# A change to a kernel

A Trainium2 kernel in raw Bass. Each change is traced through the code before it is run; then its result is given, and at the end why.

## The inputs

From the reference program:

~~~python
kernel_name = 'mk_dlrm_tower_d1_rec_r8_6b107f'
~~~

The reference program's inputs, by name, type and shape:

~~~text
r_dense_features: float32 [512, 128]
ids: int32 [512, 26]
tbl_0: float32 [125000, 128]
tbl_1: float32 [12500, 128]
tbl_2: float32 [1000, 128]
tbl_3: float32 [12500, 128]
tbl_4: float32 [1000, 128]
tbl_5: float32 [1250, 128]
tbl_6: float32 [1000, 128]
tbl_7: float32 [12500, 128]
tbl_8: float32 [1250, 128]
tbl_9: float32 [1250, 128]
tbl_10: float32 [12500, 128]
tbl_11: float32 [1250, 128]
tbl_12: float32 [1250, 128]
tbl_13: float32 [1000, 128]
tbl_14: float32 [1000, 128]
tbl_15: float32 [1250, 128]
tbl_16: float32 [1250, 128]
tbl_17: float32 [1000, 128]
tbl_18: float32 [1000, 128]
tbl_19: float32 [12500, 128]
tbl_20: float32 [1250, 128]
tbl_21: float32 [12500, 128]
tbl_22: float32 [12500, 128]
tbl_23: float32 [1000, 128]
tbl_24: float32 [1000, 128]
tbl_25: float32 [1250, 128]
W_top1: float32 [607, 512]
b_top1: float32 [512]
W_top2: float32 [512, 256]
b_top2: float32 [256]
W_top3: float32 [256, 1]
~~~

## The kernel

This version passes the check below.

~~~python
from contextlib import ExitStack
import numpy as np
import concourse.bass as bass
from concourse import mybir
F32 = mybir.dt.float32
F32R = mybir.dt.float32r
I32 = mybir.dt.int32
I16 = mybir.dt.int16
ALU = mybir.AluOpType
ACT = mybir.ActivationFunctionType
P = 128
BATCH, DIM, FIELDS = 512, 128, 26
TILES = BATCH // P
SLOTS = FIELDS + 1
HALF = (SLOTS - 1) // 2
ETS = SLOTS + 1
H1, H2 = 512, 256
ONEHOT = [2, 4, 6, 13, 14, 17, 18, 23, 24, 5, 8]
CHUNKS = [8, 8, 8, 8, 8, 8, 8, 8, 8, 10, 10]
NOH = len(ONEHOT)
CH_MAX = max(CHUNKS)
ROW_COLS = CH_MAX
GATHERED = [f for f in range(FIELDS) if f not in ONEHOT]
GROUP = [4, 4, 4, 3]
GROUPS = len(GROUP)
GROUP_AT = [sum(GROUP[:i]) for i in range(GROUPS + 1)]
DENSE_SLOT = 1
SET_SLOT = [0, 2, 4, 6, 8, 10]
GATHERED_SLOT = 12
assert GROUP_AT[-1] == len(GATHERED) and SLOTS % 2 == 1
RAWS = 3
SETS = [[0], [1, 2], [3, 4], [5, 6], [7, 8], [9, 10]]
SET_COUNT = len(SETS)
def unit_columns(u):
    n = [CHUNKS[j] for j in SETS[u // 2]]
    half, rest = min(n) // 2, (min(n) + max(n)) // 2
    cs = [*range(half), *range(min(n), rest)] if u % 2 == 0 else [*range(half, min(n)), *range(rest, max(n))]
    return [(c, s) for c in cs for s in range(len(n)) if c < n[s]]
UNITS = 2 * SET_COUNT
COLS = [unit_columns(u) for u in range(UNITS)]
COLS_MAX = max(len(q) for q in COLS)
MARKS = [[(c, [x for x, _ in q].index(c), [s for x, s in q if x == c][0], [x for x, _ in q].count(c))
          for c in sorted({x for x, _ in q})] for q in COLS]
TURN_BANKS = 3
PARTS = 8
ACT_MARKS = [1, 1, 0, 1, 1, 0, 1, 0, 1, 1, 1, 1]
ACT_AT = [3, 3, 3, 3, 3, 3, 3, 3, 3, 3, 4, 4]
def by_act(u, m):
    return ACT_AT[u] <= m < ACT_AT[u] + ACT_MARKS[u]
DVE_MARKS = [len(MARKS[u]) - ACT_MARKS[u] for u in range(UNITS)]
NEAR = SLOTS - HALF
ZCH = 3
ZF = SLOTS // ZCH
ZK = ZF * HALF
AHEAD = ZF + HALF
BLK = 32
QUADS = P // BLK
NT1, NT2 = H1 // P, H2 // P
def slot_fields():
    at = {DENSE_SLOT: 0}
    for slot, fields in zip(SET_SLOT, SETS):
        at.update({slot + s: 1 + ONEHOT[j] for s, j in enumerate(fields)})
    at.update({GATHERED_SLOT + k: 1 + f for k, f in enumerate(GATHERED)})
    return [at[slot] for slot in range(SLOTS)]
def w1_pair_rows():
    of = slot_fields()
    rows = []
    for f in range(SLOTS):
        for step in range(1, HALF + 1):
            a, b = sorted((of[f], of[(f + step) % SLOTS]))
            if a == 0:
                rows.append(DIM + b - 1)
            else:
                i, j = a - 1, b - 1
                rows.append(DIM + FIELDS + i * FIELDS - i * (i + 1) // 2 + j - i - 1)
    return rows
def dlrm_tower(nc, ids, ids_oh, dense_t, oh_tables, tables, w1_pairs, w1_dense, w2, w3, b1, b2, ident, rows, out):
    ctx = ExitStack()
    with ctx:
        def sb(name, shape, dt=F32):
            return ctx.enter_context(nc.sbuf_tensor(name, shape, dt))
        def psum(name, shape):
            return ctx.enter_context(nc.psum_tensor(name, shape, F32))
        def sem(name):
            return ctx.enter_context(nc.semaphore(name))
        ids_sb = sb("ids_sb", [P, TILES * FIELDS], I32)
        ids_bc = sb("ids_bc", [P, NOH, BATCH], I16)
        ident_sb = sb("ident_sb", [P, P])
        rows_sb = sb("rows_sb", [P, 2 * ROW_COLS + 1])
        raw = sb("raw", [P, RAWS, COLS_MAX * DIM])
        hi = sb("hi", [P, 2, COLS_MAX * DIM], F32R)
        lo = sb("lo", [P, 2, COLS_MAX * DIM], F32R)
        onehot = sb("onehot", [P, 2, COLS_MAX * BATCH], F32R)
        dist = sb("dist", [P, 2 * BATCH])
        vecs = sb("vecs", [P, BATCH, ETS])
        dense = sb("dense", [P, BATCH])
        got = sb("got", [P, TILES, len(GATHERED), DIM])
        zfull = sb("zfull", [P, SLOTS + HALF, BLK])
        pairs = sb("pairs", [P, SLOTS, HALF])
        zt = sb("zt", [ZK, ZCH, P])
        w1p_sb = sb("w1p_sb", [ZK, ZCH, H1])
        w1d_sb = sb("w1d_sb", [P, 2, H1])
        w2_sb = sb("w2_sb", [P, NT1, H2])
        w3_sb = sb("w3_sb", [P, NT2])
        b1_sb = sb("b1_sb", [P, NT1])
        b2_sb = sb("b2_sb", [P, NT2])
        h1 = sb("h1", [P, NT1, P])
        h2 = sb("h2", [P, NT2, BATCH])
        y_sb = sb("y_sb", [P, TILES])
        turn_ps = [psum(f"turn_ps{i}", [P, 512]) for i in range(TURN_BANKS)]
        gram_banks = psum("gram_ps", [P, 2, 512])
        gram_ps = gram_banks[:].rearrange("p s (b g) -> p (s b) g", g=BLK)
        zt_ps = psum("zt_ps", [P, 512])
        h1_banks = psum("h1_ps", [P, 2, 512])
        h1_ps = [h1_banks[:, i, :] for i in range(2)]
        set_banks = [gram_banks, h1_banks]
        h1_at = [h1_ps] * (TILES - 1) + [turn_ps[1:3]]
        h2_at = [[banks[m][:, 0:P] for m in range(NT2)] for banks in h1_at]
        y_ps = zt_ps[:, ZCH * P:ZCH * P + TILES]
        zt0_ps = turn_ps[0][0:ZK, 0:P]
        ids_in = sem("ids_in")
        rows_in = sem("rows_in")
        bc_in = [sem(f"bc_in{k}") for k in range(SET_COUNT)]
        table_in = [sem(f"table_in{u}") for u in range(UNITS)]
        table0_in = sem("table0_in")
        ident_in = sem("ident_in")
        dense_in = sem("dense_in")
        weights_in = sem("weights_in")
        dense_moved = sem("dense_moved")
        gathered = [[sem(f"gathered{t}_{i}") for i in range(GROUPS)] for t in range(TILES)]
        hi_ready = sem("hi_ready")
        lo_ready = sem("lo_ready")
        oh_dve = sem("oh_dve")
        dist_ready = sem("dist_ready")
        oh_act = sem("oh_act")
        looked_up = sem("looked_up")
        fixed_ready = sem("fixed_ready")
        turned = sem("turned")
        vecs_moved = sem("vecs_moved")
        gram_done = sem("gram_done")
        z_ready = sem("z_ready")
        near_ready = sem("near_ready")
        pairs_ready = sem("pairs_ready")
        zt_done = sem("zt_done")
        zt_ready = sem("zt_ready")
        zt0_ready = sem("zt0_ready")
        w1_summed = sem("w1_summed")
        h1_done = sem("h1_done")
        h1a_ready = sem("h1a_ready")
        h1b_ready = sem("h1b_ready")
        h2_done = sem("h2_done")
        h2_ready = sem("h2_ready")
        h2_far_ready = sem("h2_far_ready")
        y_done = sem("y_done")
        y_ready = sem("y_ready")
        out_done = sem("out_done")
        def walk(f0, f1):
            z = zfull[:]
            return bass.AP(z.tensor, z.offset + BLK + (BLK + 1) * f0, [z.ap[0], [BLK + 1, f1 - f0], [BLK, HALF]])
        def width(u):
            return len(COLS[u]) * DIM
        def dve_marks(u, m):
            return sum(DVE_MARKS[:u]) + sum(not by_act(u, i) for i in range(m))
        def act_marks(u, m):
            return sum(ACT_MARKS[:u]) + sum(by_act(u, i) for i in range(m))
        def mark_of(u, q):
            return [c for c, _, _, _ in MARKS[u]].index(COLS[u][q][0])
        def columns(u, m):
            c, q, s, n = MARKS[u][m]
            j = SETS[u // 2][s]
            there = onehot[:, u % 2, q * BATCH:(q + n) * BATCH].rearrange("p (n b) -> p n b", n=n)
            return there, ids_bc[:, j:j + n, :]
        block = ctx.enter_context(nc.Block())
        @block.sync
        def _(sp):
            half = width(0) // 2
            sp.dma_start(ids_bc[:, 0:len(SETS[0]), :], ids_oh[0:len(SETS[0])].rearrange("(o j) b -> o j b", o=1).to_broadcast(
                [P, len(SETS[0]), BATCH])).then_inc(bc_in[0], 16)
            sp.dma_start(raw[:, 0, 0:half], oh_tables[0][:, 0:half]).then_inc(table0_in, 16)
            sp.dma_start(raw[:, 0, half:width(0)], oh_tables[0][:, half:]).then_inc(table_in[0], 16)
            for u in range(1, UNITS):
                if u >= RAWS:
                    sp.wait_ge(lo_ready, u - RAWS + 1)
                sp.dma_start(raw[:, u % RAWS, 0:width(u)], oh_tables[u]).then_inc(table_in[u], 16)
                if u == 1:
                    sp.dma_start(ident_sb[:], ident).then_inc(ident_in, 16)
                if u % 2 == 1 and u < UNITS - 1:
                    k = u // 2 + 1
                    j, n = SETS[k][0], len(SETS[k])
                    sp.dma_start(ids_bc[:, j:j + n, :], ids_oh[j:j + n].rearrange("(o j) b -> o j b", o=1).to_broadcast(
                        [P, n, BATCH])).then_inc(bc_in[k], 16)
            sp.dma_start(dense[:], dense_t).then_inc(dense_in, 16)
            for there, here in ((w1p_sb, w1_pairs), (w1d_sb, w1_dense), (w2_sb, w2), (w3_sb, w3), (b1_sb, b1), (b2_sb, b2)):
                sp.dma_start(there[:], here).then_inc(weights_in, 16)
            sp.wait_ge(y_ready, 1)
            sp.dma_start(out, y_sb[:]).then_inc(out_done, 16)
            sp.wait_ge(out_done, 16)
        @block.gpsimd
        def _(pool):
            pool.wait_ge(ids_in, 16)
            for t in range(TILES):
                for i, k in ((i, k) for i in range(GROUPS) for k in range(GROUP_AT[i], GROUP_AT[i + 1])):
                    at = t * FIELDS + GATHERED[k]
                    nc.gpsimd.indirect_dma_start(
                        out=got[:, t, k, :], out_offset=None, in_=tables[k],
                        in_offset=bass.IndirectOffsetOnAxis(ap=ids_sb[:, at:at + 1], axis=0),
                    ).then_inc(gathered[t][i], 16)
        @block.scalar
        def _(act):
            half = width(0) // 2
            act.dma_start(rows_sb[:], rows).then_inc(rows_in, 16)
            act.dma_start(ids_sb[:], ids).then_inc(ids_in, 16)
            def split(u):
                if u >= 2:
                    act.wait_ge(looked_up, u - 1)
                if u == 0:
                    act.wait_ge(table0_in, 16)
                    nc.scalar.activation(hi[:, 0, 0:half], raw[:, 0, 0:half], ACT.Copy).then_inc(hi_ready, 1)
                    act.wait_ge(table_in[0], 16)
                    nc.scalar.activation(hi[:, 0, half:width(0)], raw[:, 0, half:width(0)], ACT.Copy).then_inc(hi_ready, 1)
                else:
                    act.wait_ge(table_in[u], 16)
                    nc.scalar.activation(hi[:, u % 2, 0:width(u)], raw[:, u % RAWS, 0:width(u)], ACT.Copy).then_inc(hi_ready, 1)
            def mark(u):
                act.wait_ge(rows_in, 16)
                act.wait_ge(bc_in[u // 2], 16)
                for m in range(ACT_AT[u], ACT_AT[u] + ACT_MARKS[u]):
                    c, _, _, fields = MARKS[u][m]
                    there, row_numbers = columns(u, m)
                    far = dist[:, 0:fields * BATCH].rearrange("p (n b) -> p n b", n=fields)
                    n = act_marks(u, m)
                    if n > 0:
                        act.wait_ge(oh_act, n)
                    nc.scalar.activation(far, row_numbers, ACT.Square, bias=rows_sb[:, ROW_COLS + c:ROW_COLS + c + 1]
                                         ).then_inc(dist_ready, 1)
                    act.wait_ge(dist_ready, n + 1)
                    nc.scalar.activation(there, far, ACT.Relu, bias=rows_sb[:, 2 * ROW_COLS:], scale=-1.0
                                         ).then_inc(oh_act, 1)
            def move_looked_up(k, b0=0, b1=BATCH):
                act.wait_ge(looked_up, 2 * k + 2)
                at, n = SET_SLOT[k], len(SETS[k])
                nc.scalar.activation(vecs[:, b0:b1, at:at + n], set_banks[k % 2][:, 0:n, b0:b1].rearrange("d s b -> d b s"),
                                     ACT.Copy).then_inc(fixed_ready, 1)
            def move_group(t, i):
                act.wait_ge(turned, GROUPS * t + i + 1)
                nc.scalar.activation(
                    vecs[:, t * P:(t + 1) * P, GATHERED_SLOT + GROUP_AT[i]:GATHERED_SLOT + GROUP_AT[i + 1]],
                    turn_ps[(GROUPS * t + i) % TURN_BANKS][:, 0:GROUP[i] * P].rearrange("d (s b) -> d b s", s=GROUP[i]),
                    ACT.Copy).then_inc(vecs_moved, 1)
            def relu_h1a(t):
                act.wait_ge(h1_done, 2 * t + 1)
                for n in range(NT1 // 2):
                    nc.scalar.activation(h1[:, n, :], h1_at[t][0][:, n * P:(n + 1) * P], ACT.Relu,
                                         bias=b1_sb[:, n:n + 1]).then_inc(h1a_ready, 1)
            def relu_h2(t):
                act.wait_ge(h2_done, NT2 * t + 1)
                nc.scalar.activation(h2[:, 0, t * P:(t + 1) * P], h2_at[t][0], ACT.Relu, bias=b2_sb[:, 0:1]).then_inc(h2_ready, 1)
            def near_pairs(t):
                act.wait_ge(z_ready, 2 * t + 1)
                if t > 0:
                    act.wait_ge(zt_done, t)
                nc.scalar.activation(pairs[:, 0:NEAR, :], walk(0, NEAR), ACT.Copy).then_inc(near_ready, 1)
            split(0)
            mark(0)
            split(1)
            mark(1)
            split(2)
            mark(2)
            move_looked_up(0)
            split(3)
            mark(3)
            move_group(0, 0)
            split(4)
            mark(4)
            move_looked_up(1)
            split(5)
            mark(5)
            move_group(0, 1)
            split(6)
            mark(6)
            move_looked_up(2)
            move_group(0, 2)
            split(7)
            mark(7)
            move_group(0, 3)
            split(8)
            mark(8)
            move_looked_up(3)
            split(9)
            mark(9)
            move_group(1, 0)
            split(10)
            mark(10)
            move_looked_up(4)
            move_group(1, 1)
            split(11)
            mark(11)
            move_group(1, 2)
            move_looked_up(5, 0, P)
            move_looked_up(5, P, BATCH)
            move_group(1, 3)
            act.wait_ge(weights_in, 6 * 16)
            move_group(2, 0)
            near_pairs(0)
            move_group(2, 1)
            relu_h1a(0)
            near_pairs(1)
            relu_h2(0)
            move_group(2, 2)
            move_group(2, 3)
            relu_h1a(1)
            move_group(3, 0)
            near_pairs(2)
            move_group(3, 1)
            relu_h2(1)
            move_group(3, 2)
            move_group(3, 3)
            relu_h1a(2)
            act.wait_ge(z_ready, 2 * (TILES - 1) + 1)
            act.wait_ge(zt_done, TILES - 1)
            nc.scalar.activation(pairs[:, 0:ZF, :], walk(0, ZF), ACT.Copy).then_inc(near_ready, 1)
            act.wait_ge(z_ready, 2 * (TILES - 1) + 2)
            nc.scalar.activation(pairs[:, ZF:NEAR, :], walk(ZF, NEAR), ACT.Copy).then_inc(near_ready, 1)
            act.wait_ge(zt_done, TILES)
            nc.scalar.activation(zt[:, 0, :], zt0_ps, ACT.Copy).then_inc(zt0_ready, 1)
            relu_h2(2)
            relu_h1a(TILES - 1)
            relu_h2(TILES - 1)
            act.wait_ge(y_done, 1)
            nc.scalar.activation(y_sb[:], y_ps, ACT.Copy).then_inc(y_ready, 1)
        @block.vector
        def _(dve):
            dve.wait_ge(rows_in, 16)
            for u in range(UNITS):
                if u % 2 == 0:
                    dve.wait_ge(bc_in[u // 2], 16)
                if u >= 2:
                    dve.wait_ge(looked_up, u - 1)
                for m, (c, _, _, _) in enumerate(MARKS[u]):
                    if by_act(u, m):
                        continue
                    there, row_numbers = columns(u, m)
                    nc.vector.tensor_scalar(there, row_numbers, rows_sb[:, c:c + 1], None, ALU.is_equal).then_inc(oh_dve, 1)
                dve.wait_ge(hi_ready, u + 2)
                nc.vector.tensor_tensor(lo[:, u % 2, 0:width(u)], raw[:, u % RAWS, 0:width(u)],
                                        hi[:, u % 2, 0:width(u)], ALU.subtract).then_inc(lo_ready, 1)
            dve.wait_ge(dense_in, 16)
            nc.vector.tensor_copy(vecs[:, :, DENSE_SLOT], dense[:]).then_inc(dense_moved, 1)
            dve.wait_ge(weights_in, 6 * 16)
            nc.vector.tensor_tensor(w1d_sb[:, 0, :], w1d_sb[:, 0, :], w1d_sb[:, 1, :], ALU.add).then_inc(w1_summed, 1)
            def pair_products(t):
                dve.wait_ge(gram_done, t + 1)
                if t > 0:
                    dve.wait_ge(near_ready, t)
                    dve.wait_ge(pairs_ready, t)
                nc.vector.transpose(zfull[:, 0:SLOTS, :], gram_ps[:, :, 0:SLOTS].rearrange("q b g -> q g b")
                                    ).then_inc(z_ready, 1)
                nc.vector.transpose(zfull[:, SLOTS:, :], gram_ps[:, :, 0:HALF].rearrange("q b g -> q g b")
                                    ).then_inc(z_ready, 1)
                dve.wait_ge(z_ready, 2 * t + 2)
                if t > 0:
                    dve.wait_ge(zt_done, t)
                nc.vector.tensor_copy(pairs[:, NEAR:, :], walk(NEAR, SLOTS)).then_inc(pairs_ready, 1)
            def zt_copy(t):
                dve.wait_ge(zt_done, t + 1)
                if t > 0:
                    dve.wait_ge(h1_done, 2 * t)
                nc.vector.tensor_copy(zt[:].rearrange("k c b -> k (c b)"), zt_ps[0:ZK, 0:ZCH * P]
                                      ).then_inc(zt_ready, 1)
            def relu_h1b(t):
                dve.wait_ge(h1_done, 2 * t + 2)
                if t > 0:
                    dve.wait_ge(h2_done, NT2 * t)
                for n in range(NT1 // 2, NT1):
                    m = n - NT1 // 2
                    nc.vector.tensor_scalar(h1[:, n, :], h1_at[t][1][:, m * P:(m + 1) * P], b1_sb[:, n:n + 1], 0.0,
                                            ALU.add, ALU.max).then_inc(h1b_ready, 1)
            def relu_h2_far(t):
                dve.wait_ge(h2_done, NT2 * t + 2)
                nc.vector.tensor_scalar(h2[:, 1, t * P:(t + 1) * P], h2_at[t][1], b2_sb[:, 1:2], 0.0, ALU.add, ALU.max
                                        ).then_inc(h2_far_ready, 1)
            pair_products(0)
            zt_copy(0)
            relu_h1b(0)
            pair_products(1)
            relu_h2_far(0)
            zt_copy(1)
            relu_h1b(1)
            pair_products(2)
            relu_h2_far(1)
            zt_copy(2)
            relu_h1b(2)
            dve.wait_ge(gram_done, TILES)
            dve.wait_ge(near_ready, TILES - 1)
            dve.wait_ge(pairs_ready, TILES - 1)
            for row, g0, g1 in ((0, 0, AHEAD), (AHEAD, AHEAD, SLOTS), (SLOTS, 0, HALF)):
                nc.vector.transpose(zfull[:, row:row + g1 - g0, :], gram_ps[:, :, g0:g1].rearrange("q b g -> q g b")
                                    ).then_inc(z_ready, 1)
            dve.wait_ge(z_ready, 2 * (TILES - 1) + 3)
            dve.wait_ge(zt_done, TILES - 1)
            nc.vector.tensor_copy(pairs[:, NEAR:, :], walk(NEAR, SLOTS)).then_inc(pairs_ready, 1)
            dve.wait_ge(zt_done, TILES + 1)
            dve.wait_ge(h1_done, 2 * (TILES - 1))
            nc.vector.tensor_copy(zt[:, 1:, :].rearrange("k c b -> k (c b)"), zt_ps[0:ZK, P:ZCH * P]).then_inc(zt_ready, 1)
            relu_h2_far(2)
            relu_h1b(TILES - 1)
            relu_h2_far(TILES - 1)
        @block.tensor
        def _(pe):
            def look_up(u):
                banks = set_banks[u // 2 % 2]
                if u >= 4 and u % 2 == 0:
                    pe.wait_ge(fixed_ready, u // 2 - 1)
                for q, (c, s) in enumerate(COLS[u]):
                    m = mark_of(u, q)
                    if by_act(u, m):
                        pe.wait_ge(oh_act, act_marks(u, m) + 1)
                    else:
                        pe.wait_ge(oh_dve, dve_marks(u, m) + 1)
                    if q == 0:
                        pe.wait_ge(hi_ready, u + 2 if u > 0 else 1)
                    if u == 0 and q == len(COLS[0]) // 2:
                        pe.wait_ge(hi_ready, 2)
                    nc.tensor.matmul(banks[:, s, :], hi[:, u % 2, q * DIM:(q + 1) * DIM],
                                     onehot[:, u % 2, q * BATCH:(q + 1) * BATCH], start=(c == 0), stop=False)
                pe.wait_ge(lo_ready, u + 1)
                for q, (c, s) in enumerate(COLS[u]):
                    last = nc.tensor.matmul(banks[:, s, :], lo[:, u % 2, q * DIM:(q + 1) * DIM],
                                            onehot[:, u % 2, q * BATCH:(q + 1) * BATCH], start=False,
                                            stop=(c == CHUNKS[SETS[u // 2][s]] - 1))
                last.then_inc(looked_up, 1)
            def turn_group(t, i):
                n = GROUPS * t + i
                pe.wait_ge(gathered[t][i], 16 * GROUP[i])
                if n >= TURN_BANKS:
                    pe.wait_ge(vecs_moved, n + 1 - TURN_BANKS)
                for k in range(GROUP[i]):
                    last = nc.tensor.transpose(turn_ps[n % TURN_BANKS][:, k * P:(k + 1) * P], got[:, t, GROUP_AT[i] + k, :],
                                               ident_sb[:])
                last.then_inc(turned, 1)
            def gram(t, part=0, parts=1):
                if part == 0:
                    pe.wait_ge(vecs_moved, GROUPS * t + GROUPS)
                    if t > 0:
                        pe.wait_ge(z_ready, 2 * t)
                for b in range(BLK * part // parts, BLK * (part + 1) // parts):
                    for j in range(QUADS):
                        v = vecs[:, t * P + BLK * j + b, 0:SLOTS]
                        last = nc.tensor.matmul(gram_ps[BLK * j:BLK * j + SLOTS, b, 0:SLOTS], v, v,
                                                start=True, stop=True)
                if part == parts - 1:
                    last.then_inc(gram_done, 1)
            def turn_pairs(t, c0=0):
                pe.wait_ge(near_ready, t + 1 if c0 == 0 else t + 2)
                for c in range(c0, ZCH):
                    if ZF * (c + 1) > NEAR >= ZF * c:
                        pe.wait_ge(pairs_ready, t + 1)
                    last = nc.tensor.transpose(zt_ps[0:ZK, c * P:(c + 1) * P],
                                               pairs[:, ZF * c:ZF * (c + 1), :].rearrange("b f s -> b (f s)"),
                                               ident_sb[:])
                last.then_inc(zt_done, 1)
            def layer1_dense(t, parts=range(NT1)):
                for n in parts:
                    bank, col = h1_at[t][n // 2], (n % 2) * P
                    nc.tensor.matmul(bank[:, col:col + P], w1d_sb[:, 0, n * P:(n + 1) * P], dense[:, t * P:(t + 1) * P],
                                     start=(n % 2 == 0), stop=False, skip_group_check=True)
            def layer1_pairs(t, parts=range(NT1), c0=0):
                pe.wait_ge(zt_ready, t + 1)
                for n in parts:
                    bank, col = h1_at[t][n // 2], (n % 2) * P
                    for c in range(c0, ZCH):
                        last = nc.tensor.matmul(bank[:, col:col + P], w1p_sb[:, c, n * P:(n + 1) * P], zt[:, c, :],
                                                start=False, stop=(c == ZCH - 1), skip_group_check=True)
                    if n % 2 == 1:
                        last.then_inc(h1_done, 1)
            def layer2(t):
                for m in range(NT2):
                    for n in range(NT1):
                        if m == 0 and n == 0:
                            pe.wait_ge(h1a_ready, NT1 // 2 * (t + 1))
                        if m == 0 and n >= NT1 // 2:
                            pe.wait_ge(h1b_ready, NT1 // 2 * t + n - NT1 // 2 + 1)
                        last = nc.tensor.matmul(h2_at[t][m], w2_sb[:, n, m * P:(m + 1) * P],
                                                h1[:, n, :], start=(n == 0), stop=(n == NT1 - 1))
                    last.then_inc(h2_done, 1)
            def layer3(t):
                for m in range(NT2):
                    pe.wait_ge(h2_far_ready if m else h2_ready, t + 1)
                    last = nc.tensor.matmul(y_ps[:, t:t + 1], h2[:, m, t * P:(t + 1) * P], w3_sb[:, m:m + 1],
                                            start=(m == 0), stop=(m == NT2 - 1))
                if t == TILES - 1:
                    last.then_inc(y_done, 1)
            look_up(0)
            look_up(1)
            look_up(2)
            pe.wait_ge(ident_in, 16)
            turn_group(0, 0)
            look_up(3)
            look_up(4)
            turn_group(0, 1)
            look_up(5)
            turn_group(0, 2)
            look_up(6)
            turn_group(0, 3)
            look_up(7)
            look_up(8)
            turn_group(1, 0)
            look_up(9)
            turn_group(1, 1)
            look_up(10)
            turn_group(1, 2)
            look_up(11)
            turn_group(1, 3)
            pe.wait_ge(fixed_ready, SET_COUNT)
            pe.wait_ge(dense_moved, 1)
            gram(0, 0, PARTS)
            pe.wait_ge(weights_in, 6 * 16)
            pe.wait_ge(w1_summed, 1)
            gram(0, 1, PARTS)
            pe.wait_ge(fixed_ready, SET_COUNT + 1)
            layer1_dense(0, [0])
            gram(0, 2, PARTS)
            gram(0, 3, PARTS)
            layer1_dense(0, [1])
            gram(0, 4, PARTS)
            gram(0, 5, PARTS)
            layer1_dense(0, [2])
            gram(0, 6, PARTS)
            layer1_dense(0, [3])
            gram(0, 7, PARTS)
            turn_group(2, 0)
            turn_group(2, 1)
            gram(1, 0, PARTS)
            gram(1, 1, PARTS)
            turn_pairs(0)
            gram(1, 2, PARTS)
            gram(1, 3, PARTS)
            layer1_pairs(0, [0])
            gram(1, 4, PARTS)
            layer1_pairs(0, [1])
            gram(1, 5, PARTS)
            layer1_pairs(0, [2])
            gram(1, 6, PARTS)
            layer1_pairs(0, [3])
            gram(1, 7, PARTS)
            layer2(0)
            turn_group(2, 2)
            turn_pairs(1)
            turn_group(2, 3)
            gram(2, 0, PARTS)
            gram(2, 1, PARTS)
            pe.wait_ge(h2_ready, 1)
            pe.wait_ge(h2_far_ready, 1)
            layer1_dense(1, [0])
            gram(2, 2, PARTS)
            layer1_dense(1, [1])
            gram(2, 3, PARTS)
            layer1_dense(1, [2])
            gram(2, 4, PARTS)
            layer1_dense(1, [3])
            gram(2, 5, PARTS)
            layer1_pairs(1, [0])
            gram(2, 6, PARTS)
            layer1_pairs(1, [1])
            gram(2, 7, PARTS)
            layer1_pairs(1, [2, 3])
            turn_group(3, 0)
            layer2(1)
            turn_group(3, 1)
            turn_pairs(2)
            pe.wait_ge(h2_ready, 2)
            pe.wait_ge(h2_far_ready, 2)
            layer1_dense(2)
            turn_group(3, 2)
            layer1_pairs(2)
            turn_group(3, 3)
            layer3(0)
            layer3(1)
            gram(3, 0, PARTS)
            gram(3, 1, PARTS)
            layer1_dense(3, [0])
            gram(3, 2, PARTS)
            gram(3, 3, PARTS)
            layer1_dense(3, [1])
            gram(3, 4, PARTS)
            gram(3, 5, PARTS)
            layer1_dense(3, [2])
            gram(3, 6, PARTS)
            layer1_dense(3, [3])
            gram(3, 7, PARTS)
            layer2(2)
            pe.wait_ge(near_ready, TILES)
            nc.tensor.transpose(zt0_ps, pairs[:, 0:ZF, :].rearrange("b f s -> b (f s)"), ident_sb[:]).then_inc(zt_done, 1)
            turn_pairs(TILES - 1, 1)
            pe.wait_ge(zt0_ready, 1)
            for n in range(NT1):
                bank, col = h1_at[TILES - 1][n // 2], (n % 2) * P
                nc.tensor.matmul(bank[:, col:col + P], w1p_sb[:, 0, n * P:(n + 1) * P], zt[:, 0, :],
                                 start=False, stop=False, skip_group_check=True)
            layer1_pairs(TILES - 1, c0=1)
            layer3(2)
            layer2(TILES - 1)
            layer3(TILES - 1)
def kernel(**inputs):
    import concourse.bacc as bacc
    from concourse.bass_utils import run_bass_kernel_spmd
    a = {k: np.asarray(v) for k, v in inputs.items()}
    ids = a["ids"]
    w1 = a["W_top1"]
    row_of = (np.arange(P)[:, None] + P * np.arange(CH_MAX)[None, :]).astype(np.float32)
    rows = np.concatenate([row_of, -row_of, np.ones((P, 1), np.float32)], axis=1)
    arrays = {
        "ids": ids.reshape(P, TILES * FIELDS),
        "ids_oh": np.concatenate([ids[:, f].reshape(P, TILES).T.reshape(BATCH) for f in ONEHOT]).reshape(NOH, BATCH).astype(np.int16),
        "dense_t": a["r_dense_features"].reshape(P, TILES, DIM).transpose(2, 1, 0).reshape(DIM, BATCH),
        "w1_pairs": w1[w1_pair_rows()].reshape(ZCH, ZK, H1).transpose(1, 0, 2),
        "w1_dense": np.stack([w1[:DIM], w1[-DIM:]], axis=1),
        "w2": a["W_top2"].reshape(NT1, P, H2).transpose(1, 0, 2),
        "w3": a["W_top3"].reshape(NT2, P).T,
        "b1": a["b_top1"].reshape(NT1, P).T,
        "b2": a["b_top2"].reshape(NT2, P).T,
        "ident": np.eye(P, dtype=np.float32),
        "rows": rows,
    }
    padded = [np.concatenate([a[f"tbl_{f}"], np.zeros((n * P - len(a[f"tbl_{f}"]), DIM), np.float32)])
              for f, n in zip(ONEHOT, CHUNKS)]
    for u in range(UNITS):
        arrays[f"oh_{u}"] = np.concatenate([padded[SETS[u // 2][s]][c * P:(c + 1) * P] for c, s in COLS[u]], axis=1)
    for f in GATHERED:
        arrays[f"tbl_{f}"] = a[f"tbl_{f}"]
    arrays = {k: np.ascontiguousarray(v) for k, v in arrays.items()}
    nc = bacc.Bacc("TRN2", target_bir_lowering=False, num_devices=1)
    d = {k: nc.dram_tensor(k, v.shape, mybir.dt.from_np(v.dtype), kind="ExternalInput").ap()
         for k, v in arrays.items()}
    y = nc.dram_tensor("y", (BATCH, 1), F32, kind="ExternalOutput").ap()
    dlrm_tower(nc, d["ids"], d["ids_oh"], d["dense_t"], [d[f"oh_{u}"] for u in range(UNITS)],
               [d[f"tbl_{f}"] for f in GATHERED], d["w1_pairs"], d["w1_dense"], d["w2"], d["w3"],
               d["b1"], d["b2"], d["ident"], d["rows"], y.rearrange("(p t) o -> p (t o)", t=TILES))
    r = run_bass_kernel_spmd(nc, [arrays], core_ids=[0])
    return r.results[0]["y"]
~~~

## The check

Each version is built for the chip and then run in the instruction-level simulator with its race detector on. The run must end, and the outputs must be finite and agree with the reference within bounds. A version can fail by a data race, a semaphore race, a deadlock, NaN or inf, wrong values, a read of memory that it has not written, or a refusal by the build. The simulator fills memory that was never written with NaN and refuses most reads of bytes that still belong to an earlier tile. The race detector takes semaphore waits and drains, with what follows from them, as order. Queue order serves between TensorE's matmuls and transposes, except in the row-tile case below; on another engine it does not order a compute instruction's write after an earlier compute instruction's read, whatever the distance. It also counts as data races, when nothing orders them, two engines on one PSUM bank and 32-partition quadrant, reads included; two matmuls from different row tiles of one tiling mode into one bank and quadrant; and two Pool instructions in which different Q7 cores both read or both write the same 16 partitions, the cores being counted from each operand's start partition. A wait on an engine's compute instruction covers its earlier compute instructions. Most reads of SBUF or PSUM bytes last written under another tensor's name are refused, padding included.

## Change 1, to the kernel above

~~~diff
--- before.py
+++ after.py
@@ -15,21 +15,21 @@
 HALF = (SLOTS - 1) // 2
 ETS = SLOTS + 1
 H1, H2 = 512, 256
-ONEHOT = [2, 4, 6, 13, 14, 17, 18, 23, 24, 5, 8]
-CHUNKS = [8, 8, 8, 8, 8, 8, 8, 8, 8, 10, 10]
+ONEHOT = [2, 4, 6, 13, 14, 17, 18, 23, 24, 5, 8, 9]
+CHUNKS = [8, 8, 8, 8, 8, 8, 8, 8, 8, 10, 10, 10]
 NOH = len(ONEHOT)
 CH_MAX = max(CHUNKS)
 ROW_COLS = CH_MAX
 GATHERED = [f for f in range(FIELDS) if f not in ONEHOT]
-GROUP = [4, 4, 4, 3]
+GROUP = [4, 4, 3, 3]
 GROUPS = len(GROUP)
 GROUP_AT = [sum(GROUP[:i]) for i in range(GROUPS + 1)]
-DENSE_SLOT = 1
+DENSE_SLOT = 23
 SET_SLOT = [0, 2, 4, 6, 8, 10]
-GATHERED_SLOT = 12
+GROUP_SLOT = [12, 16, 20, 24]
 assert GROUP_AT[-1] == len(GATHERED) and SLOTS % 2 == 1
 RAWS = 3
-SETS = [[0], [1, 2], [3, 4], [5, 6], [7, 8], [9, 10]]
+SETS = [[0, 1], [2, 3], [4, 5], [6, 7], [8, 9], [10, 11]]
 SET_COUNT = len(SETS)
 def unit_columns(u):
     n = [CHUNKS[j] for j in SETS[u // 2]]
@@ -42,8 +42,9 @@
 MARKS = [[(c, [x for x, _ in q].index(c), [s for x, s in q if x == c][0], [x for x, _ in q].count(c))
           for c in sorted({x for x, _ in q})] for q in COLS]
 TURN_BANKS = 3
+PAUSES = (39, 41, 51)
 PARTS = 8
-ACT_MARKS = [1, 1, 0, 1, 1, 0, 1, 0, 1, 1, 1, 1]
+ACT_MARKS = [0, 1, 1, 1, 1, 0, 1, 1, 1, 1, 1, 1]
 ACT_AT = [3, 3, 3, 3, 3, 3, 3, 3, 3, 3, 4, 4]
 def by_act(u, m):
     return ACT_AT[u] <= m < ACT_AT[u] + ACT_MARKS[u]
@@ -60,7 +61,7 @@
     at = {DENSE_SLOT: 0}
     for slot, fields in zip(SET_SLOT, SETS):
         at.update({slot + s: 1 + ONEHOT[j] for s, j in enumerate(fields)})
-    at.update({GATHERED_SLOT + k: 1 + f for k, f in enumerate(GATHERED)})
+    at.update({GROUP_SLOT[i] + k: 1 + GATHERED[GROUP_AT[i] + k] for i in range(GROUPS) for k in range(GROUP[i])})
     return [at[slot] for slot in range(SLOTS)]
 def w1_pair_rows():
     of = slot_fields()
@@ -104,8 +105,8 @@
         w3_sb = sb("w3_sb", [P, NT2])
         b1_sb = sb("b1_sb", [P, NT1])
         b2_sb = sb("b2_sb", [P, NT2])
-        h1 = sb("h1", [P, NT1, P])
-        h2 = sb("h2", [P, NT2, BATCH])
+        h1 = sb("h1", [P, 2, NT1, P])
+        h2 = dist[:].rearrange("p (m b) -> p m b", m=NT2)
         y_sb = sb("y_sb", [P, TILES])
         turn_ps = [psum(f"turn_ps{i}", [P, 512]) for i in range(TURN_BANKS)]
         gram_banks = psum("gram_ps", [P, 2, 512])
@@ -114,8 +115,10 @@
         h1_banks = psum("h1_ps", [P, 2, 512])
         h1_ps = [h1_banks[:, i, :] for i in range(2)]
         set_banks = [gram_banks, h1_banks]
-        h1_at = [h1_ps] * (TILES - 1) + [turn_ps[1:3]]
-        h2_at = [[banks[m][:, 0:P] for m in range(NT2)] for banks in h1_at]
+        h1_at = [[h1_ps[t % 2][:, n * P:(n + 1) * P] for n in range(NT1)] for t in range(TILES - 1)]
+        h2_at = [[h1_ps[t % 2][:, m * P:(m + 1) * P] for m in range(NT2)] for t in range(TILES - 1)]
+        h1_at.append([turn_ps[1 + n // 2][:, n % 2 * P:(n % 2 + 1) * P] for n in range(NT1)])
+        h2_at.append([turn_ps[1 + m][:, 0:P] for m in range(NT2)])
         y_ps = zt_ps[:, ZCH * P:ZCH * P + TILES]
         zt0_ps = turn_ps[0][0:ZK, 0:P]
         ids_in = sem("ids_in")
@@ -174,6 +177,7 @@
         @block.sync
         def _(sp):
             half = width(0) // 2
+            sp.dma_start(ids_sb[:], ids).then_inc(ids_in, 16)
             sp.dma_start(ids_bc[:, 0:len(SETS[0]), :], ids_oh[0:len(SETS[0])].rearrange("(o j) b -> o j b", o=1).to_broadcast(
                 [P, len(SETS[0]), BATCH])).then_inc(bc_in[0], 16)
             sp.dma_start(raw[:, 0, 0:half], oh_tables[0][:, 0:half]).then_inc(table0_in, 16)
@@ -201,6 +205,8 @@
             for t in range(TILES):
                 for i, k in ((i, k) for i in range(GROUPS) for k in range(GROUP_AT[i], GROUP_AT[i + 1])):
                     at = t * FIELDS + GATHERED[k]
+                    if t * len(GATHERED) + k in PAUSES:
+                        pool.wait_ge(gram_done, PAUSES.index(t * len(GATHERED) + k) + 1)
                     nc.gpsimd.indirect_dma_start(
                         out=got[:, t, k, :], out_offset=None, in_=tables[k],
                         in_offset=bass.IndirectOffsetOnAxis(ap=ids_sb[:, at:at + 1], axis=0),
@@ -209,7 +215,6 @@
         def _(act):
             half = width(0) // 2
             act.dma_start(rows_sb[:], rows).then_inc(rows_in, 16)
-            act.dma_start(ids_sb[:], ids).then_inc(ids_in, 16)
             def split(u):
                 if u >= 2:
                     act.wait_ge(looked_up, u - 1)
@@ -244,13 +249,13 @@
             def move_group(t, i):
                 act.wait_ge(turned, GROUPS * t + i + 1)
                 nc.scalar.activation(
-                    vecs[:, t * P:(t + 1) * P, GATHERED_SLOT + GROUP_AT[i]:GATHERED_SLOT + GROUP_AT[i + 1]],
+                    vecs[:, t * P:(t + 1) * P, GROUP_SLOT[i]:GROUP_SLOT[i] + GROUP[i]],
                     turn_ps[(GROUPS * t + i) % TURN_BANKS][:, 0:GROUP[i] * P].rearrange("d (s b) -> d b s", s=GROUP[i]),
                     ACT.Copy).then_inc(vecs_moved, 1)
             def relu_h1a(t):
                 act.wait_ge(h1_done, 2 * t + 1)
                 for n in range(NT1 // 2):
-                    nc.scalar.activation(h1[:, n, :], h1_at[t][0][:, n * P:(n + 1) * P], ACT.Relu,
+                    nc.scalar.activation(h1[:, t % 2, n, :], h1_at[t][n], ACT.Relu,
                                          bias=b1_sb[:, n:n + 1]).then_inc(h1a_ready, 1)
             def relu_h2(t):
                 act.wait_ge(h2_done, NT2 * t + 1)
@@ -267,55 +272,55 @@
             split(2)
             mark(2)
             move_looked_up(0)
+            move_group(0, 0)
             split(3)
             mark(3)
-            move_group(0, 0)
             split(4)
             mark(4)
             move_looked_up(1)
+            move_group(0, 1)
             split(5)
             mark(5)
-            move_group(0, 1)
+            move_group(0, 2)
             split(6)
             mark(6)
             move_looked_up(2)
-            move_group(0, 2)
+            move_group(0, 3)
             split(7)
             mark(7)
-            move_group(0, 3)
             split(8)
             mark(8)
             move_looked_up(3)
+            move_group(1, 0)
             split(9)
             mark(9)
-            move_group(1, 0)
+            move_group(1, 1)
             split(10)
             mark(10)
             move_looked_up(4)
-            move_group(1, 1)
+            move_group(1, 2)
             split(11)
             mark(11)
-            move_group(1, 2)
             move_looked_up(5, 0, P)
             move_looked_up(5, P, BATCH)
             move_group(1, 3)
             act.wait_ge(weights_in, 6 * 16)
             move_group(2, 0)
             near_pairs(0)
+            near_pairs(1)
+            relu_h1a(0)
             move_group(2, 1)
-            relu_h1a(0)
-            near_pairs(1)
+            relu_h1a(1)
             relu_h2(0)
             move_group(2, 2)
             move_group(2, 3)
-            relu_h1a(1)
+            relu_h2(1)
             move_group(3, 0)
             near_pairs(2)
             move_group(3, 1)
-            relu_h2(1)
+            relu_h1a(2)
             move_group(3, 2)
             move_group(3, 3)
-            relu_h1a(2)
             act.wait_ge(z_ready, 2 * (TILES - 1) + 1)
             act.wait_ge(zt_done, TILES - 1)
             nc.scalar.activation(pairs[:, 0:ZF, :], walk(0, ZF), ACT.Copy).then_inc(near_ready, 1)
@@ -369,11 +374,8 @@
                                       ).then_inc(zt_ready, 1)
             def relu_h1b(t):
                 dve.wait_ge(h1_done, 2 * t + 2)
-                if t > 0:
-                    dve.wait_ge(h2_done, NT2 * t)
                 for n in range(NT1 // 2, NT1):
-                    m = n - NT1 // 2
-                    nc.vector.tensor_scalar(h1[:, n, :], h1_at[t][1][:, m * P:(m + 1) * P], b1_sb[:, n:n + 1], 0.0,
+                    nc.vector.tensor_scalar(h1[:, t % 2, n, :], h1_at[t][n], b1_sb[:, n:n + 1], 0.0,
                                             ALU.add, ALU.max).then_inc(h1b_ready, 1)
             def relu_h2_far(t):
                 dve.wait_ge(h2_done, NT2 * t + 2)
@@ -381,13 +383,13 @@
                                         ).then_inc(h2_far_ready, 1)
             pair_products(0)
             zt_copy(0)
+            pair_products(1)
             relu_h1b(0)
-            pair_products(1)
-            relu_h2_far(0)
             zt_copy(1)
             relu_h1b(1)
+            relu_h2_far(0)
+            relu_h2_far(1)
             pair_products(2)
-            relu_h2_far(1)
             zt_copy(2)
             relu_h1b(2)
             dve.wait_ge(gram_done, TILES)
@@ -459,29 +461,33 @@
                                                pairs[:, ZF * c:ZF * (c + 1), :].rearrange("b f s -> b (f s)"),
                                                ident_sb[:])
                 last.then_inc(zt_done, 1)
+            def first_of_bank(t, n):
+                return n == 0 or (t == TILES - 1 and n == NT1 // 2)
             def layer1_dense(t, parts=range(NT1)):
                 for n in parts:
-                    bank, col = h1_at[t][n // 2], (n % 2) * P
-                    nc.tensor.matmul(bank[:, col:col + P], w1d_sb[:, 0, n * P:(n + 1) * P], dense[:, t * P:(t + 1) * P],
-                                     start=(n % 2 == 0), stop=False, skip_group_check=True)
+                    nc.tensor.matmul(h1_at[t][n], w1d_sb[:, 0, n * P:(n + 1) * P], dense[:, t * P:(t + 1) * P],
+                                     start=first_of_bank(t, n), stop=False, skip_group_check=True)
             def layer1_pairs(t, parts=range(NT1), c0=0):
                 pe.wait_ge(zt_ready, t + 1)
                 for n in parts:
-                    bank, col = h1_at[t][n // 2], (n % 2) * P
                     for c in range(c0, ZCH):
-                        last = nc.tensor.matmul(bank[:, col:col + P], w1p_sb[:, c, n * P:(n + 1) * P], zt[:, c, :],
+                        last = nc.tensor.matmul(h1_at[t][n], w1p_sb[:, c, n * P:(n + 1) * P], zt[:, c, :],
                                                 start=False, stop=(c == ZCH - 1), skip_group_check=True)
                     if n % 2 == 1:
                         last.then_inc(h1_done, 1)
             def layer2(t):
+                one_bank = t < TILES - 1
                 for m in range(NT2):
                     for n in range(NT1):
                         if m == 0 and n == 0:
                             pe.wait_ge(h1a_ready, NT1 // 2 * (t + 1))
-                        if m == 0 and n >= NT1 // 2:
+                            if one_bank:
+                                pe.wait_ge(h1b_ready, NT1 // 2 * (t + 1))
+                        if m == 0 and n >= NT1 // 2 and not one_bank:
                             pe.wait_ge(h1b_ready, NT1 // 2 * t + n - NT1 // 2 + 1)
-                        last = nc.tensor.matmul(h2_at[t][m], w2_sb[:, n, m * P:(m + 1) * P],
-                                                h1[:, n, :], start=(n == 0), stop=(n == NT1 - 1))
+                        last = nc.tensor.matmul(h2_at[t][m], w2_sb[:, n, m * P:(m + 1) * P], h1[:, t % 2, n, :],
+                                                start=(n == 0 and not (one_bank and m > 0)), stop=(n == NT1 - 1),
+                                                skip_group_check=True)
                     last.then_inc(h2_done, 1)
             def layer3(t):
                 for m in range(NT2):
@@ -492,23 +498,23 @@
                     last.then_inc(y_done, 1)
             look_up(0)
             look_up(1)
-            look_up(2)
             pe.wait_ge(ident_in, 16)
             turn_group(0, 0)
+            look_up(2)
             look_up(3)
+            turn_group(0, 1)
             look_up(4)
-            turn_group(0, 1)
+            turn_group(0, 2)
             look_up(5)
-            turn_group(0, 2)
+            turn_group(0, 3)
             look_up(6)
-            turn_group(0, 3)
             look_up(7)
+            turn_group(1, 0)
             look_up(8)
-            turn_group(1, 0)
+            turn_group(1, 1)
             look_up(9)
-            turn_group(1, 1)
+            turn_group(1, 2)
             look_up(10)
-            turn_group(1, 2)
             look_up(11)
             turn_group(1, 3)
             pe.wait_ge(fixed_ready, SET_COUNT)
@@ -529,64 +535,60 @@
             layer1_dense(0, [3])
             gram(0, 7, PARTS)
             turn_group(2, 0)
-            turn_group(2, 1)
+            layer1_dense(1, [0, 1])
             gram(1, 0, PARTS)
             gram(1, 1, PARTS)
-            turn_pairs(0)
+            layer1_dense(1, [2])
             gram(1, 2, PARTS)
             gram(1, 3, PARTS)
-            layer1_pairs(0, [0])
+            turn_pairs(0)
             gram(1, 4, PARTS)
-            layer1_pairs(0, [1])
             gram(1, 5, PARTS)
-            layer1_pairs(0, [2])
+            layer1_dense(1, [3])
             gram(1, 6, PARTS)
-            layer1_pairs(0, [3])
             gram(1, 7, PARTS)
+            layer1_pairs(0)
+            turn_pairs(1)
+            turn_group(2, 1)
+            layer1_pairs(1)
             layer2(0)
             turn_group(2, 2)
-            turn_pairs(1)
             turn_group(2, 3)
+            layer2(1)
+            pe.wait_ge(h2_ready, 1)
+            pe.wait_ge(h2_far_ready, 1)
             gram(2, 0, PARTS)
             gram(2, 1, PARTS)
-            pe.wait_ge(h2_ready, 1)
-            pe.wait_ge(h2_far_ready, 1)
-            layer1_dense(1, [0])
+            layer1_dense(2, [0])
             gram(2, 2, PARTS)
-            layer1_dense(1, [1])
             gram(2, 3, PARTS)
-            layer1_dense(1, [2])
+            layer1_dense(2, [1])
             gram(2, 4, PARTS)
-            layer1_dense(1, [3])
             gram(2, 5, PARTS)
-            layer1_pairs(1, [0])
+            layer1_dense(2, [2])
             gram(2, 6, PARTS)
-            layer1_pairs(1, [1])
+            layer1_dense(2, [3])
             gram(2, 7, PARTS)
-            layer1_pairs(1, [2, 3])
             turn_group(3, 0)
-            layer2(1)
-            turn_group(3, 1)
-            turn_pairs(2)
-            pe.wait_ge(h2_ready, 2)
-            pe.wait_ge(h2_far_ready, 2)
-            layer1_dense(2)
-            turn_group(3, 2)
-            layer1_pairs(2)
-            turn_group(3, 3)
             layer3(0)
             layer3(1)
+            turn_pairs(2)
+            turn_group(3, 1)
+            layer1_pairs(2)
+            turn_group(3, 2)
+            turn_group(3, 3)
+            pe.wait_ge(vecs_moved, GROUPS * (TILES - 1) + 2)
+            layer1_dense(3, [0])
             gram(3, 0, PARTS)
             gram(3, 1, PARTS)
-            layer1_dense(3, [0])
+            layer1_dense(3, [1])
             gram(3, 2, PARTS)
             gram(3, 3, PARTS)
-            layer1_dense(3, [1])
+            layer1_dense(3, [2])
             gram(3, 4, PARTS)
             gram(3, 5, PARTS)
-            layer1_dense(3, [2])
+            layer1_dense(3, [3])
             gram(3, 6, PARTS)
-            layer1_dense(3, [3])
             gram(3, 7, PARTS)
             layer2(2)
             pe.wait_ge(near_ready, TILES)
@@ -594,8 +596,7 @@
             turn_pairs(TILES - 1, 1)
             pe.wait_ge(zt0_ready, 1)
             for n in range(NT1):
-                bank, col = h1_at[TILES - 1][n // 2], (n % 2) * P
-                nc.tensor.matmul(bank[:, col:col + P], w1p_sb[:, 0, n * P:(n + 1) * P], zt[:, 0, :],
+                nc.tensor.matmul(h1_at[TILES - 1][n], w1p_sb[:, 0, n * P:(n + 1) * P], zt[:, 0, :],
                                  start=False, stop=False, skip_group_check=True)
             layer1_pairs(TILES - 1, c0=1)
             layer3(2)
~~~

### Trace

1. The diff in order.
- Constants: field 9 joins `ONEHOT`. `GROUP` is [4,4,3,3], `DENSE_SLOT` 23, `GROUP_SLOT` new, every set has two fields. `PAUSES` new, `ACT_MARKS` changed.
- `slot_fields` uses `GROUP_SLOT`.
- `h1` gains a parity dim; `h2` becomes a view of `dist`.
- `h1_at`/`h2_at`: tiles 0–2 each lie in the single bank `h1_ps[t % 2]`; tile 3 in `turn_ps[1]`, `turn_ps[2]`.
- The `ids_sb` DMA moves from ACT to SP. Pool waits on `gram_done` at `PAUSES`.
- ACT: `move_group`, `relu_h1a` operands, new order.
- DVE: `relu_h1b` loses `wait_ge(h2_done, NT2 * t)`; new order.
- PE: `first_of_bank`, new `layer2` waits and start flags, new order, new wait `vecs_moved >= 14`.

2. Constants. 14 gathered fields = 4+4+3+3. Slots: sets 0–11, groups 12–15, 16–19, 20–22, dense 23, group 24–26. All 27 are filled once. Columns per unit: sets (8,8) give 8 and 8; set 4 (8,10) gives c 0–3 twice plus c 8, so 9 and 9; set 5 (10,10) gives 10 and 10. `COLS_MAX` goes from 10 to 10. Units 10 and 11 have 5 marks, so `ACT_AT` 4 is valid. Unit 0 has 8 columns, `half` = 4 columns, matching `q == len(COLS[0]) // 2`.

3. Space. Growth per partition: `ids_bc` +1024 B, `h1` +2048 B. Shrinkage: `got` 30720 to 28672, `h2` −4096. The net is −3072 B. PSUM allocations are unchanged at 8 banks.

4. `h2` on `dist`. Shape [P, 2, 512] fits 1024 columns, and the name is the same tensor. Does an `h2` write meet ACT's last read of `dist`? That read is the Relu of `mark(11)`, with `oh_act` waited by PE in `look_up(11)`. `relu_h2` and `relu_h2_far` wait on `h2_done`, which PE raises later. Ordered.

5. Can `PAUSES` deadlock? Index = 14t + k.
- 39 is t=2, k=11, group (2,3), needs `gram_done >= 1`.
- 41 is t=2, k=13, group (2,3), needs 2.
- 51 is t=3, k=9, group (3,2), needs 3.
`gram(0)` needs groups of tile 0, `gram(1)` those of tile 1; both end before `turn_group(2, 3)` on PE. `gram(2, 7)` needs gathers up to 41 and precedes `turn_group(3, 2)`. No cycle passes through Pool.

6. Lookup phase, PE against ACT.
- `turn_group(0,0)` follows `look_up(1)` and needs only gathers. ACT's `move_group(0,0)` follows `move_looked_up(0)` (`looked_up >= 2`).
- `turn_group(0,3)` (n=3) needs `vecs_moved >= 1`, given before `split(3)`.
- `look_up(6)` needs `fixed_ready >= 2`, `split(6)`, `mark(6)`. Before these ACT needs `turned >= 3`, given after `look_up(4)`.
- `move_group(0,3)` needs `turned >= 4`, given before `look_up(6)`.
- `move_group(1,0)` precedes `split(9)`; PE turns it before `look_up(8)`. (1,1) precedes `look_up(9)`, (1,2) precedes `look_up(10)`.
- `mark(0)` issues nothing; `mark(1)` has n=0 and waits `dist_ready >= 1`.
The phase completes.

7. Later phase up to tile 0's layer 1. `layer1_dense(1)` writes `h1_ps[1]` after `fixed_ready >= 7`, which covers both reads of set 5. `turn_pairs(0)` needs `near_ready 1` and `pairs_ready 1`, both depending on `gram_done 1` only. `gram(1,0)` waits `z_ready >= 2`. `layer1_pairs(0)` waits `zt_ready >= 1` from `zt_copy(0)`. ACT's `near_pairs(1)` waits `z_ready >= 3` and `zt_done >= 1`; DVE's `pair_products(1)` needs `gram_done 2`, raised before `layer1_pairs(0)`. Every wait is satisfiable.

8. PSUM flags. The Trainium skill, page "PSUM — Partial Sum Buffer", states that a first matmul clears the written-bits of the whole bank on its quadrants, and that later matmuls overwrite where the bit is clear. For t<3, n=0 starts, n=1..3 overwrite disjoint columns, and the pair matmuls add. In `layer2`, m=0 n=0 clears the bank, so m=1 n=0 overwrites columns 128–255. Values hold if timing is sound.

9. Who touches `h1_ps[0]` for tile 0? All four `h1_at[0][n]` are columns 0–127, 128–255, 256–383, 384–511 of one 2 KiB bank on all 128 partitions. `layer1_pairs(0)` runs n=0..3 back to back, and `if n % 2 == 1: last.then_inc(h1_done, 1)` gives 1 after n=1 and 2 after n=3. `relu_h1a(0)` has `act.wait_ge(h1_done, 2 * t + 1)`, which is 1, then reads `h1_at[0][0]` and `h1_at[0][1]`.

10. Is that read ordered after PE's writes for n=2 and n=3? ACT's preceding waits are `turned >= 9`, `z_ready >= 3` and `zt_done >= 1`. `z_ready 3` follows `gram_done 2`, which PE raises before `layer1_pairs(0)`. None covers n=2, 3. In the other direction, PE issues n=2 with only `zt_ready >= 1`, and waits on `h1a_ready` first in `layer2(0)`. Before the change n=2, 3 went to the other bank. The same skill page states that a different address in one bank and quadrant still collides. ACT's read and PE's writes are unordered in one bank: a data race.

11. ACT against DVE. `relu_h1b(0)` waits `h1_done >= 2` and reads columns 256–511 of `h1_ps[0]`. Does any wait link it to `relu_h1a(0)`? DVE's earlier waits, among them `gram_done >= 2`, `near_ready >= 1`, `pairs_ready`, `z_ready` and `zt_done >= 1`, do not cover ACT's Relu. ACT waits on no `h1b_ready`. The check counts two engines on one bank and quadrant, reads included, so this pair is a second race, independent of step 10.

12. Layer 2 repeats it. `h2_at[0][0]` and `h2_at[0][1]` share `h1_ps[0]`. `relu_h2(0)` waits `h2_done >= 1` while PE writes m=1, and `relu_h2_far(0)` reads the bank with no tie to ACT.

13. Remaining places.
- `turn_pairs(1)` overwrites `zt_ps` after `layer1_pairs(0)` waited `zt_ready 1`. Covered.
- The removed `h2_done` wait: `relu_h1b(2)` writes `h1[:, 0]` after `h1_done >= 6`, later on PE than `layer2(0)`'s reads. Covered by parity.
- `layer1_dense(2)` reuses `h1_ps[0]` after `h2_ready 1` and `h2_far_ready 1`.
- `layer1_dense(3, [0])` writes `turn_ps[1]`, last turned by n=13; `vecs_moved >= 14` covers it. n=2 writes `turn_ps[2]` (n=14) after `gram(3,0)` waits `vecs_moved >= 16`.
- `relu_h1a(1)` precedes `relu_h2(0)` on ACT; `layer1_pairs(1)` precedes `layer2(0)` on PE, so no cycle arises. DVE's `zt_copy(1)` needs `zt_done 2` and `h1_done 2`, both earlier on PE.
- `ids_in` keeps one DMA and one waiter.

14. Weighing. Space shrinks, shapes and engines stay legal, and no deadlock, unwritten read or wrong index turned up. The missing order on bank `h1_ps[0]` holds on every schedule. The forecast is a PSUM bank data race at `relu_h1a(0)`, against the n=2, 3 matmuls of `layer1_pairs(0)` or against `relu_h1b(0)`, ahead of the layer-2 conflicts.

Verdict before the run: it fails with a data race (chance of passing: 3 in 100).

### Result

The version failed with a data race.

~~~text
PsumBankConflict: PSUM bank conflict (core 0): Activation READ(h1_ps) and the earlier PE WRITE(h1_ps) both use PSUM bank 6, partitions 0-31, and nothing orders them: the earlier instruction is PE instruction #515 and engine Activation is only synchronized with PE instructions through #509.
Prior Instruction I-1276 :  PE Matmult out=[dt.float32@h1_ps_set+384:[[1024, 128], [1, 128]]] in=[dt.float32@zt_set+256:[[384, 117], [1, 128]], dt.float32@w1p_sb_set+1408:[[1536, 117], [1, 128]]] start_tensor_calc=False stop_tensor_calc=True tile_size=(128, 128) tile_position=(0, 0)  update:S[h1_done]++1
Current Instruction I-407 : ACT Activation wait:S[h1_done]>=1 out=[dt.float32@h1_set:[[1024, 128], [1, 128]]] in=[dt.float32@h1_ps_set:[[1024, 128], [1, 128]], dt.float32@b1_sb_set:[[4, 128], [1, 1]], 1, 0] func=ActivationFunctionType.Relu  update:S[h1a_ready]++1
~~~

## Trying a fix

Step 10 found this: PE #515 writes `h1_ps` at +384, the n=3 columns of bank 6, while Activation, released by `h1_done` >= 1, is ordered only through #509. The repair must also order the pairs of steps 11 and 12.

~~~diff
--- before.py
+++ after.py
@@ -254,10 +254,10 @@
                     ACT.Copy).then_inc(vecs_moved, 1)
             def relu_h1a(t):
-                act.wait_ge(h1_done, 2 * t + 1)
+                act.wait_ge(h1_done, 2 * t + (2 if t < TILES - 1 else 1))
                 for n in range(NT1 // 2):
                     nc.scalar.activation(h1[:, t % 2, n, :], h1_at[t][n], ACT.Relu,
                                          bias=b1_sb[:, n:n + 1]).then_inc(h1a_ready, 1)
             def relu_h2(t):
-                act.wait_ge(h2_done, NT2 * t + 1)
+                act.wait_ge(h2_done, NT2 * t + (2 if t < TILES - 1 else 1))
                 nc.scalar.activation(h2[:, 0, t * P:(t + 1) * P], h2_at[t][0], ACT.Relu, bias=b2_sb[:, 0:1]).then_inc(h2_ready, 1)
             def near_pairs(t):
@@ -375,4 +375,6 @@
             def relu_h1b(t):
                 dve.wait_ge(h1_done, 2 * t + 2)
+                if t < TILES - 1:
+                    dve.wait_ge(h1a_ready, NT1 // 2 * (t + 1))
                 for n in range(NT1 // 2, NT1):
                     nc.vector.tensor_scalar(h1[:, t % 2, n, :], h1_at[t][n], b1_sb[:, n:n + 1], 0.0,
@@ -380,4 +382,6 @@
             def relu_h2_far(t):
                 dve.wait_ge(h2_done, NT2 * t + 2)
+                if t < TILES - 1:
+                    dve.wait_ge(h2_ready, t + 1)
                 nc.vector.tensor_scalar(h2[:, 1, t * P:(t + 1) * P], h2_at[t][1], b2_sb[:, 1:2], 0.0, ALU.add, ALU.max
                                         ).then_inc(h2_far_ready, 1)
~~~

For tiles 0 to 2 the bank passes from PE to ACT to DVE, in layer 1 and in layer 2, and PE already waits for both readers before reusing it. Tile 3 keeps two banks and its old counts. The new risk is a deadlock, but each awaited ACT instruction precedes, in its queue, anything that needs the blocked DVE work. No space changes. A hidden fault in the reordered tail is the remaining doubt. Chance of passing: 90 in 100.

The patched version passed the check.

The run confirms that the four wait changes together clear the reported pair and leave no deadlock or wrong value that the check finds; the patched version was not run on a chip. No run tested the layer-2 waits alone. The patch cures the fault. For tiles 0–2 it gives up the overlap of each ACT read with DVE's reads of that bank and, except for `relu_h2(2)`, with the same layer's remaining matmuls of that tile. The reverse order, ACT waiting for DVE, is likely another place to mend.

## Why change 1 failed

Two engines may not use one bank and quadrant unordered. The check counts this, and the Trainium skill, page "PSUM — Partial Sum Buffer", agrees that disjoint columns still collide. Before the change `h1_at[t][n // 2]` sent n=2, 3 to the other bank, so the same wait was enough. By that page, overlap on a chip raises `PSUM_COLLISION` and mostly gives wrong reads (not run).

The trace in hindsight. Steps 9 and 10 decided it. The message bears out PE, the first of the two partners that step 14 left open for `relu_h1a(0)`. The races of steps 11 and 12 were not shown by a run of their own; the patched version orders those pairs as well.

Three false statements, all harmless:
- Step 6, `turn_group(0,0)` "needs only gathers": it also reads `ident_sb`, and PE waits on `ident_in` just before it.
- Step 6, "`mark(0)` issues nothing": it issues two waits, on `rows_in` and `bc_in[0]`, and no activation.
- Step 7, "depending on `gram_done 1` only": `near_pairs(0)` also queues behind `weights_in` and `move_group(2, 0)`, which needs `turned >= 9`; `turn_group(2, 0)` precedes `turn_pairs(0)` on PE.

To carry over. When a change packs PSUM blocks from two banks into one, recheck each reader's waits: every matmul that writes that bank and quadrant must be ordered before the read or after it, whichever side waits, and accesses by ACT and DVE to that bank and quadrant must be ordered with each other.
